# A change to a kernel

A Trainium2 kernel in raw Bass. Each change is traced through the code before it is run; then its result is given, and at the end why.

## The inputs

From the reference program:

~~~python
kernel_name = 'mk_prb_d1_jaxref_r4_e54384'
_drawn_inputs = setup_inputs
def setup_inputs(seed: int=0):
    np.random.seed(seed)
    _w = jnp.asarray
    def _L0_attn_setup():
        import jax, jax.numpy as jnp
        import numpy as np
        NUM_HEADS = 16
        ROPE_BASE = 10000.0
        def _rotate_half(x):
            xr = x.reshape(*x.shape[:-1], -1, 2)
            x1, x2 = (xr[..., 0], xr[..., 1])
            return jnp.stack((-x2, x1), axis=-1).reshape(x.shape)
        def _rope(x):
            hd = x.shape[-1]
            n = x.shape[-2]
            inv_freq = 1.0 / ROPE_BASE ** (jnp.arange(0, hd, 2, dtype=jnp.float32) / hd)
            freqs = jnp.outer(jnp.arange(n, dtype=jnp.float32), inv_freq)
            freqs = jnp.repeat(freqs, 2, axis=-1)
            return x * jnp.cos(freqs) + _rotate_half(x) * jnp.sin(freqs)
        key = jax.random.key(seed)
        k0, k1, k2 = jax.random.split(key, 3)
        B, N, D = (2, 512, 256)
        X = jax.random.normal(k0, (B, N, D), jnp.float32)
        Wqkv = jax.random.normal(k1, (D, 3 * D), jnp.float32) * D ** (-0.5)
        Wout = jax.random.normal(k2, (D, D), jnp.float32) * D ** (-0.5)
        bout = jnp.zeros((D,), jnp.float32)
        return {'X': X, 'Wqkv': Wqkv, 'Wout': Wout, 'bout': bout}
    _L0_attn_in = _L0_attn_setup()
    def _L0_ffn_setup():
        import jax, jax.numpy as jnp
        import numpy as np
        NUM_TRUE = 8
        NUM_NULL = 2
        NUM_EXPERTS = NUM_TRUE + NUM_NULL
        TOP_K = 2
        key = jax.random.key(seed)
        k0, k1, k2 = jax.random.split(key, 3)
        B, S, D = (4, 512, 256)
        inputs = jax.random.normal(k0, (B, S, D), dtype=jnp.float32)
        gate_w = jax.random.normal(k1, (NUM_EXPERTS, D), dtype=jnp.float32) * 0.02
        gate_b = jnp.zeros((NUM_EXPERTS,), dtype=jnp.float32)
        expert_w = jax.random.normal(k2, (NUM_TRUE, D, D), dtype=jnp.float32) * 0.02
        expert_b = jnp.zeros((NUM_TRUE, D), dtype=jnp.float32)
        return {'inputs': inputs, 'gate_w': gate_w, 'gate_b': gate_b, 'expert_w': expert_w, 'expert_b': expert_b}
    _L0_ffn_in = _L0_ffn_setup()
    _d = {'L0_attn_X': _L0_attn_in['X'], 'L0_attn_Wqkv': _L0_attn_in['Wqkv'], 'L0_attn_Wout': _L0_attn_in['Wout'], 'L0_attn_bout': _L0_attn_in['bout'], 'L0_ffn_gate_w': _L0_ffn_in['gate_w'], 'L0_ffn_gate_b': _L0_ffn_in['gate_b'], 'L0_ffn_expert_w': _L0_ffn_in['expert_w'], 'L0_ffn_expert_b': _L0_ffn_in['expert_b']}
    _x0 = _d['L0_attn_X']
    _d['L0_attn_X'] = jax.random.normal(jax.random.fold_in(jax.random.key(seed), 1), (2, 2048, 256), dtype=_x0.dtype)
    del _x0
    return _d
def setup_inputs(seed=0):
    import zlib
    import numpy as np
    out = dict(_drawn_inputs(seed))
    spreads = {'L0_attn_bout': (0.0, 0.1), 'L0_ffn_gate_b': (0.0, 0.1), 'L0_ffn_expert_b': (0.0, 0.1)}
    factors = {}
    for name, (base, spread) in spreads.items():
        noise = np.random.default_rng([zlib.crc32(name.encode()), seed]).standard_normal(out[name].shape)
        drawn = base * np.exp(spread * noise) if base else spread * noise
        out[name] = jnp.asarray(drawn.astype(out[name].dtype))
    for name, factor in factors.items():
        out[name] = (out[name] * factor).astype(out[name].dtype)
    return out
~~~

## The kernel

This version passes the check below. Parts that the changes do not touch are left out, as marked.

~~~python
from contextlib import ExitStack
import numpy as np
import concourse.bass as bass
from concourse import mybir
ALU = mybir.AluOpType
ACT = mybir.ActivationFunctionType
AX = mybir.AxisListType
F32 = mybir.dt.float32
BF16 = mybir.dt.bfloat16
U32 = mybir.dt.uint32
F16 = mybir.dt.float16
P = 128
B, N, D = 2, 2048, 256
HEADS, HD = 16, 16
EXPERTS, GATES = 8, 10
# ... lines 16 to 18 left out
TT = N // P
TILES = B * TT
CH = 512
CT = CH // P
CHUNKS = N // CH
QKT = 2 * D // P
HG = 4
GROUPS = B * HEADS // HG
# ... lines 27 to 29 left out
SIDES = 2
PAIRS = HG // SIDES
ROW0 = P // SIDES
PR = 3 * HD
MR = 2
# ... lines 35 to 38 left out
ONE = 1
# ... lines 40 to 42 left out
def load_heads(engine, qk_s, into, of, parts, chunks, g, done):
    for a in range(SIDES):
        hs = slice(a * PAIRS, (a + 1) * PAIRS)
        for n, p in enumerate(parts):
            for odd in range(2):
                at = a * ROW0 + n * HD + odd * (HD // 2)
                engine.dma_start(into[at:at + HD // 2, chunks, :, :].rearrange("r c q n -> r c (q n)"),
                                 qk_s[of, p, chunks, odd, g, :, hs, :].rearrange("c d q n -> d c (q n)")).then_inc(done, 16)
Q_PARTS, K_PARTS = (0, 0, 1), (0, 1, 0)
LOADS = 3 * SIDES * 2
def project(nc, x, wqk, wvg, we, be, bout, gb, cos, sin, qk_s, v_s, we_s, be_s, xd, ys, acc, xn, escale, idx, unscale, etab, bo,
            hot, ge, eye, later, identf, identh, lane, number, at, Qs, Ks):
    with ExitStack() as ctx:
        sb = lambda n, s, d=F32: ctx.enter_context(nc.sbuf_tensor(n, s, d))
        sems = []
        def sem(n):
            sems.append(ctx.enter_context(nc.semaphore(n)))
            return sems[-1]
# ... lines 61 to 108 left out
        psT = ctx.enter_context(nc.psum_tensor("psT", [P, 2, CH], F32))
        psQ = ctx.enter_context(nc.psum_tensor("psQ", [P, 2, CH], F32))
        psV = ctx.enter_context(nc.psum_tensor("psV", [P, CT, CH], F32))
        x_in = [ctx.enter_context(nc.semaphore(f"x_in{i}")) for i in range(B * CHUNKS)]
        w2_in = [ctx.enter_context(nc.semaphore(f"w2_in{i}")) for i in range(2)]
        be_in = ctx.enter_context(nc.semaphore("be_in"))
# ... lines 115 to 158 left out
        tables = sem("tables")
# ... lines 160 to 164 left out
        LAST = NB * CHUNKS - 1
        block = ctx.enter_context(nc.Block())
        @block.sync
        def _(sp):
            def load_x(s, into):
                j, b = divmod(s, NB)
                sp.dma_start(acc[:, b * TT + j * CT:b * TT + (j + 1) * CT, :],
# ... lines 172 to 185 left out
            for s in range(4, NB * CHUNKS):
# ... lines 187 to 194 left out
            def stores(s, j, b):
# ... lines 196 to 203 left out
            for j in range(CHUNKS):
                for b in range(NB):
                    e = 2 * j + b
                    sp.wait_ge(xn_ok, ONE + e + 1)
                    sp.dma_start(xd[(b * TT + j * CT) * P:(b * TT + (j + 1) * CT) * P, :].rearrange("(t p) d -> p t d", p=P),
                                 xn[:, b * TT + j * CT:b * TT + (j + 1) * CT, :]).then_inc(spare, 16)
                    stores(e, j, b)
# ... lines 211 to 213 left out
            for b in range(2):
                sp.wait_ge(v_stored[b], ONE + 16 * CHUNKS)
                sp.wait_ge(e_stored[b], ONE + 16 * EXPERTS // 2)
            for k in range(QKT):
                sp.wait_ge(part_stored[k], ONE + 16 * NB * CHUNKS)
# ... lines 219 to 221 left out
            sp.wait_ge(spare, ONE + 16 * (2 + NB * CHUNKS))
        @block.gpsimd
        def _(pool):
# ... lines 225 to 255 left out
            nc.gpsimd.iota(lane[:, :], pattern=[[1, P]], base=0, channel_multiplier=0,
                           allow_small_or_imprecise_dtypes=True).then_inc(tables, 1)
            for i in range(2):
                nc.gpsimd.iota(number[:, i * TT:(i + 1) * TT], pattern=[[P, TT]], base=-i * TT * P, channel_multiplier=1,
                               allow_small_or_imprecise_dtypes=True).then_inc(tables, 1)
# ... lines 261 to 266 left out
            nc.gpsimd.memset(identf[:, :], 0.0).then_inc(pool_b, 1)
            nc.gpsimd.memset(identh[:, :], 0.0).then_inc(pool_b, 1)
            pool.wait_ge(pool_b, ONE + 4)
            for a in range(SIDES):
                rows = slice(a * ROW0, (a + 1) * ROW0)
                for i in range(2):
                    pool.wait_ge(const_b, ONE + 2 * (2 * a + i))
                    nc.gpsimd.affine_select(out=later[rows, i, :], in_=later[rows, i, :], compare_op=ALU.is_ge, fill=LOW,
                                            base=i * ROW0, pattern=[[-1, P]], channel_multiplier=1).then_inc(const_b, 1)
                    pool.wait_ge(const_b, ONE + 2 * (2 * a + i) + 1)
                    nc.gpsimd.affine_select(out=eye[rows, i, :], in_=eye[rows, i, :], compare_op=ALU.not_equal, fill=1.0,
                                            base=i * ROW0, pattern=[[-1, P]], channel_multiplier=1).then_inc(const_b, 1)
            pool.wait_ge(const_b, ONE + 4 * SIDES)
            for unit in (identf, identh):
                nc.gpsimd.affine_select(out=unit[:, :], in_=unit[:, :], compare_op=ALU.not_equal, fill=1.0, base=0,
                                        pattern=[[-1, P]], channel_multiplier=1).then_inc(const_b, 1)
            pool.wait_ge(const_b, ONE + 4 * SIDES + 2)
# ... lines 284 to 301 left out
            for j in range(CHUNKS):
# ... lines 303 to 315 left out
        def _(act):
# ... lines 317 to 323 left out
            def copy_v(s, j, b):
# ... lines 325 to 330 left out
                nc.scalar.activation(lg[:, bass.ds(b * TT + j * CT, CT), :], psV[:, :, D:D + GATES], ACT.Copy,
                                     scale=g_scale).then_inc(lg_ok, 1)
            def normal_x(s, j, b):
                act.wait_ge(less_ok, ONE + s + 1)
                for t in range(CT):
                    tile = j * CT + b * TT + t
                    ins = nc.scalar.activation(xn[:, tile, :], acc[:, tile, :], ACT.Identity, bias=less[b][:, t:t + 1],
# ... lines 338 to 348 left out
            for parts, whole, cols, of in QKV_PARTS:
                nc.scalar.activation(parts[:, 0, :, cols], whole[:, :, cols], ACT.Copy, scale=wscale[:, of:of + 1]
# ... lines 351 to 383 left out
            for j in range(CHUNKS):
                body(j, j == 0, j == CHUNKS - 1)
# ... lines 386 to 391 left out
            load_heads(act, qk_s, Ks[0], 1, K_PARTS, slice(0, CHUNKS), 0, ahead_in)
            load_heads(act, qk_s, Qs[0], 0, Q_PARTS, slice(0, CHUNKS), 0, ahead_in)
        @block.vector
        def _(dve):
            def tile_of(j, b, t):
                return acc[:, bass.ds(j * CT + b * TT + t, 1), :].rearrange("p o d -> p (o d)")
# ... lines 398 to 418 left out
            def scales(at, cols, ps):
                nc.vector.tensor_reduce(wexp[:, cols], ps, AX.X, ALU.max).then_inc(w_step, 1)
                dve.wait_ge(w_step, ONE + at + 1)
                nc.vector.tensor_scalar_max(wexp[:, cols], wexp[:, cols], 1e-28).then_inc(w_step, 1)
                dve.wait_ge(w_step, ONE + at + 2)
                nc.vector.tensor_single_scalar(wexp[:, cols].bitcast(U32), wexp[:, cols].bitcast(U32), 0x7F800000,
                                               ALU.bitwise_and).then_inc(w_step, 1)
                dve.wait_ge(w_step, ONE + at + 3)
                nc.vector.tensor_scalar_mul(unscale[:, cols], wexp[:, cols], 2.0 ** -14 / XSCALE).then_inc(w_step, 1)
                nc.vector.tensor_scalar(wscale[:, cols].bitcast(U32), wexp[:, cols].bitcast(U32), -1.0,
                                        float((2 * 127 + 14) << 23), ALU.mult, ALU.add).then_inc(w_step, 1)
            def max_qkv():
                for whole, cols, of in ((wqk_sb, slice(0, 2 * D), OF_QK), (wvg_sb, slice(0, D), OF_V),
                                        (wvg_sb, slice(D, D + GATES), OF_G)):
                    ins = nc.vector.tensor_reduce(wmax[:, of:of + 1], whole[:, :, cols], AX.XY, ALU.max,
# ... lines 434 to 438 left out
            def scale_qkv():
# ... lines 440 to 443 left out
                for n, (parts, whole, cols, of) in enumerate(QKV_PARTS):
                    dve.wait_ge(wh_ok, ONE + n + 1)
                    nc.vector.scalar_tensor_tensor(out=parts[:, 1, :, cols], in0=whole[:, :, cols],
                                                   scalar=wscale[:, of:of + 1], in1=parts[:, 0, :, cols],
# ... lines 448 to 514 left out
            for j in range(CHUNKS):
                body(j, j == 0, j == CHUNKS - 1)
# ... lines 517 to 566 left out
            ahead = psV[:, 0, 0:TILES * EXPERTS].rearrange("p (t e) -> p t e", e=EXPERTS)
            dve.wait_ge(exp_ok, ONE + 1)
            step(nc.vector.tensor_tensor(lg[:, :, true], ahead, row(first[:, 0, :], EXPERTS), ALU.add))
# ... lines 570 to 583 left out
            step(nc.vector.tensor_copy(at[:, :, :], cut[:, :, :]))
# ... lines 585 to 591 left out
        def _(pe):
            def transposes(s, j, b):
                pe.wait_ge(xn_ok, ONE + s + 1)
                pe.wait_ge(xl_ok, ONE + KC * s)
                for k in range(KC):
                    for t in range(CT):
                        ins = pe.transpose(psT[:, k, t * P:(t + 1) * P], xn[:, j * CT + b * TT + t, k * P:(k + 1) * P],
# ... lines 599 to 605 left out
            def values(s, b):
                pe.wait_ge(lg_ok, ONE + s)
                for t in range(CT):
                    rows = slice(t * P, (t + 1) * P)
                    product(psV[:, t, 0:D + GATES], lambda x, w, k: xp[b][:, x, k, rows], lambda x, w, k: wvp[:, w, k, :]
                            ).then_inc(vg_ps, 1)
            def queries(s, b, q):
                pe.wait_ge(rope_ok[(q + 2) % QKT], ONE + s + q // 2)
                cols = slice(q * P, (q + 1) * P)
                product(psQ[:, q % 2, :], lambda x, w, k: wqp[:, w, k, cols], lambda x, w, k: xp[b][:, x, k, :]
# ... lines 616 to 639 left out
            for j in range(CHUNKS):
                body(j, j == CHUNKS - 1)
# ... lines 642 to 656 left out
def attend(nc, qk_s, v_s, we_s, be_s, xd, ys, wout, escale, idx, unscale, etab, Qs, Ks, Vs, xn, acc, hot, ge, eye, later, identf,
           identh, wo, on, wsel, bo, second, lane, number, at):
    with ExitStack() as ctx:
        sb = lambda n, s, d=F32: ctx.enter_context(nc.sbuf_tensor(n, s, d))
        sems = []
        def sem(n):
            sems.append(ctx.enter_context(nc.semaphore(n)))
            return sems[-1]
        pair = lambda n: [sem(f"{n}{i}") for i in range(2)]
        each = lambda n, m: [[sem(f"{n}{i}{c}") for c in range(m)] for i in range(2)]
        NPR = 4
# ... lines 668 to 679 left out
        minus = flat[:, 13 * CH:14 * CH].bitcast(F16).rearrange("p (q n) -> p q n", q=PAIRS)
        joined = [flat[:, (14 + i) * CH:(15 + i) * CH].bitcast(BF16).rearrange("p (a n) -> p a n", a=SIDES) for i in range(2)]
        probs = [sb(f"probs{i}", [P, HG, CH]) for i in range(NPR)]
        ones = sb("ones", [P, CH], F16)
        MQ = HG * CT
        KB = CHUNKS
        blk = sb("blk", [P, CHUNKS * MQ, KB])
        nm = sb("nm", [P, SIDES, MQ // SIDES])
# ... lines 688 to 698 left out
        SB = 3
        psS = ctx.enter_context(nc.psum_tensor("psS", [P, SB, CH], F32))
        psP = ctx.enter_context(nc.psum_tensor("psP", [P, 2, 2 * CH], F32))
        psO = ctx.enter_context(nc.psum_tensor("psO", [P, CH], F32))
# ... lines 703 to 705 left out
        m_in = each("m_in", CHUNKS)
        blank = ctx.enter_context(nc.semaphore("blank"))
        one_rows = sem("one_rows")
        s_ps = sem("s_ps")
        s_read = [sem(f"s_read{i}") for i in range(SB)]
# ... lines 711 to 714 left out
        HALVES = SIDES
        item_ps = pair("item_ps")
        item_ok = pair("item_ok")
# ... lines 718 to 720 left out
        lists_ok = sem("lists_ok")
        ids_step = sem("ids_step")
        ids_ok = sem("ids_ok")
        x_got = [ctx.enter_context(nc.semaphore(f"x_got{i}")) for i in range(2)]
        x_high = sem("x_high")
        x_split = sem("x_split")
        e_in = pair("e_in")
        y_stored = pair("y_stored")
        y_in = [ctx.enter_context(nc.semaphore(f"y_in{i}")) for i in range(2)]
        gate_step_b = sem("gate_step_b")
        bout_ok = sem("bout_ok")
        bt_ok = sem("bt_ok")
        ones_ok = sem("ones_ok")
        added = sem("added")
        minus_ok = sem("minus_ok")
        apart_ps = sem("apart_ps")
        apart_ok = sem("apart_ok")
        WALK = (3, 2, 0, 1)
        FREED = {2: 1, 1: 0}
        def tiles(c):
            whole = [(i / (CT * c - 1), i) for i in range(CT * c)]
            return [kt for _, kt in sorted(whole + [((d + 0.1) / CT, CT * c + d) for d in range(CT)])]
        units = [(c, kt) for c in WALK for kt in tiles(c)]
        NU = len(units)
        diag = [kt - CT * c if kt >= CT * c else None for c, kt in units]
        q0s = [0 if d is None else d * P for d in diag]
        ends = [u for u in range(NU) if u == NU - 1 or units[u + 1][0] != units[u][0]]
        HEAD = [i % SIDES * PAIRS + i // SIDES for i in range(HG)]
        PV0 = ONE + NPR
        DG = sum(d is not None for d in diag)
        MLOADS = 16 * SIDES
        def of_chunk(ahead, c):
            head, full = [], []
            for qt in range(c * CT, c * CT + CT):
                w = (qt % CT + 1) * P
                if 2 * w <= CH:
                    head.append(("q", ahead, qt, 0, PAIRS, c, w, True))
                else:
                    head += [("q", ahead, qt, p, 1, c, w, True) for p in range(PAIRS)]
                full += [("q", ahead, qt, p, 1, kc, CH, False) for kc in range(c) for p in range(PAIRS)]
# ... lines 761 to 763 left out
        def with_m(chunks, carried):
            seq = []
            for ahead, c in chunks:
                its = of_chunk(ahead, c)
# ... lines 768 to 770 left out
                carried = (ahead, c)
            return seq
        first_order = with_m([(1, 3), (1, 0)], None)
        JOINED = CHUNKS - 1
        joins = [x for x in first_order if x[0] == "q" and not x[7] and x[5] == 0]
        first_items = [x for x in first_order if not (x[0] == "q" and not x[7] and x[5] == 1)]
        NF = len(first_items)
        EG = MTILES_USED // 2 // 4
        PE_ORDER = {
# ... lines 780 to 790 left out
            "behind": (
# ... lines 792 to 803 left out
        def order_of(kind):
# ... lines 805 to 808 left out
            order, ns, nv, half, pairs = [], SB, 0, None, dict(x=0, y=0, r=0)
# ... lines 810 to 827 left out
            assert not queue and not outs and nv == NU and ns == NU * HG + (SB if more else 0)
            assert kind != "experts" or pairs == dict(x=EG, y=EG, r=0)
            return order
        KINDS = ("plain", "route", "experts", "behind", "last")
        orders = {kind: order_of(kind) for kind in KINDS}
        KIND = ["plain", "route"] + ["experts"] * 4 + ["behind", "last"]
        def is_item(order, at):
            x = order[at]
            return x[0] in "mor" or x[0] == "q" and any(y[:-1] == x[:-1] for y in order[:at])
        lists = {kind: [x for at, x in enumerate(orders[kind]) if is_item(orders[kind], at)] for kind in KINDS}
        NI = {kind: len(lists[kind]) for kind in KINDS}
        assert all(NI[kind] % 2 == 0 for kind in ("plain", "route", "experts", "behind"))
# ... lines 840 to 844 left out
        for i in range(SB):
            NTH["s", 0, 0, i] = len(NTH)
        for g in range(GROUPS):
            for x in orders[KIND[g]]:
                if x[0] == "s":
                    NTH[("s", g) + x[1:] if x[1] < NU else ("s", g + 1, 0, x[2])] = len(NTH)
                elif x[0] in "xy":
                    NTH[x[0], EG * (g - 2) + x[1]] = len(NTH)
        def wait_read(engine, k):
            engine.wait_ge(s_read[k % SB], ONE + k // SB + 1)
        BEFORE = [sum(NI[kind] // 2 for kind in KIND[:g]) for g in range(GROUPS)]
        def uses(g, n):
            return BEFORE[g] + (NF + n) // 2
        def pair_of(g, i):
            return (EG * (g - 2) + i) % 2, (EG * (g - 2) + i) // 2
# ... lines 860 to 866 stand in the diff
            HC = CHUNKS // 2
            def load_q(g, r, half):
                load_heads(sp, qk_s, Qs[r], 0, Q_PARTS, slice(half * HC, (half + 1) * HC), g, q_in[r][half])
            def load_k(g, r, half):
                load_heads(sp, qk_s, Ks[r], 1, K_PARTS, slice(half * HC, (half + 1) * HC), g, k_in[r][half])
            def load_v(g, r, half):
                ts = slice(half * HC * CT, (half + 1) * HC * CT)
                w = g % (HEADS // HG) * HG * VW
                sp.dma_start(Vs[r][:, ts, :], v_s[g // (HEADS // HG), :, ts, w:w + HG * VW]).then_inc(v_in[r], 16)
            def load(g, r, half):
# ... lines 877 to 879 left out
            def store_m(slot, count, turn, r, c):
                sp.wait_ge(item_ok[slot], ONE + count + 1)
                for a in range(SIDES):
                    sp.dma_start(Qs[r][a * ROW0 + PR:a * ROW0 + PR + MR, c, :, :].rearrange("r q n -> r (q n)"),
                                 nmT[turn % 2][a * MROWS // SIDES:(a + 1) * MROWS // SIDES, :]).then_inc(m_in[r][c], 16)
# ... lines 885 to 895 left out
            for r in range(2):
                for a in range(SIDES):
                    sp.dma_start(Ks[r][a * ROW0 + PR:a * ROW0 + PR + MR, :, :, :].rearrange("r c q n -> r (c q) n"),
                                 ones[0:MR, :].unsqueeze(1).to_broadcast([MR, CHUNKS * PAIRS, CH])
# ... lines 900 to 902 left out
            n = first_items.index(("m", 1, 3))
# ... lines 904 to 907 left out
            for g in range(GROUPS):
# ... lines 909 to 911 left out
                for at, x in enumerate(order):
# ... lines 913 to 921 left out
                    elif x[0] == "pv" and x[1] in ends and units[x[1]][0] in FREED and g < GROUPS - 2:
                        u = x[1]
                        sp.wait_ge(pv_ok, PV0 + NU * g + u + 1)
# ... lines 925 to 931 left out
                    n += is_item(order, at)
            sp.wait_ge(wo_in, ONE + 16)
        @block.gpsimd
        def _(pool):
            for every in sems:
                pool.sem_inc(every, PV0 if every is pv_ok else ONE)
            def mask(g, u):
                for h in range(HG):
                    wait_read(pool, NTH["s", g, u, h])
                v = probs[u % NPR][:, :, q0s[u]:q0s[u] + P]
# ... lines 942 to 951 left out
            def tables(n):
                nc.gpsimd.tensor_scalar(at_row[:, n, :], lane[:, :], at[:, 1, n:n + 1], None, ALU.is_equal
                                        ).then_inc(lists_ok, 1)
                t = n % TILES
                nc.gpsimd.tensor_scalar(at_tile[:, n, :], lane[:, 0:MTILES], at[:, 0, n:n + 1], number[:, t:t + 1],
                                        ALU.is_equal, ALU.mult).then_inc(lists_ok, 1)
# ... lines 958 to 961 left out
                                                 ).then_inc(x_got[n % 2], 16)
            def split(n):
                pool.wait_ge(x_got[n % 2], 16 * 2 * (n // 2 + 1))
                if n >= 2:
                    pool.wait_ge(s_ps, ONE + NTH["x", n - 2] + 1)
                rows = xt[n % 2].rearrange("p t d -> p (t d)")
                nc.gpsimd.tensor_copy(xs[n % 2][:, 0, :], rows).then_inc(x_high, 1)
                pool.wait_ge(x_high, ONE + n + 1)
                nc.gpsimd.tensor_tensor(xs[n % 2][:, 1, :], rows, xs[n % 2][:, 0, :], ALU.subtract).then_inc(x_split, 1)
                if n + 2 < MTILES_USED // 2:
# ... lines 972 to 978 stand in the diff
                    split(0)
                for x in [("s", 0, i) for i in range(SB)] + orders[KIND[g]]:
                    if x[0] == "s" and x[2] == HG - 1 and x[1] < NU:
                        u = x[1]
                        if diag[u] is not None:
# ... lines 984 to 990 stand in the diff
                        if g == 1 and u == ends[1]:
                            pool.wait_ge(ids_ok, ONE + 1)
                            for i in range(2):
                                nc.gpsimd.memset(bt[i], 0.0).then_inc(bt_ok, 1)
                            for n in range(2):
                                fetch(n)
                        if (g, u) in fetched:
                            passed(g, u)
                            if fetched[g, u] == (0, 0):
                                for i in range(2):
                                    pool.wait_ge(y_stored[i], ONE + 16 * EG * 2)
                                    pool.wait_ge(e_in[i], ONE + 16 * LOADS_E * EG * 2)
                            elif fetched[g, u] == (0, 1):
                                pool.wait_ge(pv_ok, PV0 + NU * g)
# ... lines 1005 to 1010 left out
        def _(act):
            exp_scale = act.alloc_register("exp_scale")
            act.reg_load(exp_scale, escale[0:1, 0:1].bitcast(U32))
            def body(g):
                    order = orders[KIND[g]]
                    def copy_out(n):
                        act.wait_ge(pv_ok, PV0 + NU * g + ends[n] + 1)
                        act.wait_ge(r_ok, ONE + max(CHUNKS * g + n - 1, 0))
                        nc.scalar.copy(ot[n % 2][:, :], psO[:, :]).then_inc(o_copied, 1)
                    def probabilities(u, i):
                        h, k, q0 = HEAD[i], NTH["s", g, u, i], q0s[u]
                        if i == 0:
                            act.wait_ge(pv_ok, PV0 + NU * g + u + 1 - NPR)
                        act.wait_ge(s_ps, ONE + k + 1)
                        nc.scalar.activation(probs[u % NPR][:, h, q0:CH], psS[:, k % SB, q0:CH], ACT.Exp,
                                             scale=exp_scale).then_inc(s_read[k % SB], 1)
                        if i == HG - 1 and u - COPY_LAG in ends:
                            copy_out(ends.index(u - COPY_LAG))
                        if i == HG - 1 and u == NU - 1:
                            copy_out(CHUNKS - 1)
                    for i in range(SB):
                        probabilities(0, i)
                    for x in order:
                        if x[0] == "s" and x[1] < NU:
                            probabilities(x[1], x[2])
                        elif x[0] in "xy":
                            k = NTH[x[0], EG * (g - 2) + x[1]]
                            buf, before = pair_of(g, x[1])
                            act.wait_ge(s_ps, ONE + k + 1)
                            if x[0] == "x":
                                nc.scalar.copy(xT[buf].rearrange("p w n -> p (w n)"), psS[:, k % SB, :].bitcast(F16)
                                               ).then_inc(s_read[k % SB], 1)
                            else:
                                act.wait_ge(y_stored[buf], ONE + 16 * before)
                                nc.scalar.copy(yt[buf], psS[:, k % SB, :]).then_inc(s_read[k % SB], 1)
            for a in range(SIDES):
                rows = slice(a * ROW0, a * ROW0 + PR)
# ... lines 1048 to 1057 stand in the diff
                body(g)
        @block.vector
        def _(dve):
            MS = 3
            def parts(turn, c, waits):
                at = MS * turn
                for slot, count in waits:
                    dve.wait_ge(item_ok[slot], ONE + count + 1)
                halves = nmp[:, 0:MROWS].rearrange("p (a i m) -> p a i m", a=SIDES, i=MR)
                nc.vector.tensor_reduce(nm[:, :, :].rearrange("p a m -> p (a m)"), blk[:, c * MQ:(c + 1) * MQ, :], AX.X,
                                        ALU.max, negate=True).then_inc(m_step, 1)
                dve.wait_ge(m_step, ONE + at + 1)
                nc.vector.tensor_scalar_mul(halves[:, :, 0, :], nm[:, :, :], MSCALE).then_inc(m_step, 1)
                dve.wait_ge(m_step, ONE + at + 2)
                nc.vector.scalar_tensor_tensor(out=halves[:, :, 1, :], in0=nm[:, :, :], scalar=MSCALE,
                                               in1=halves[:, :, 0, :], op0=ALU.mult, op1=ALU.subtract
                                               ).then_inc(m_step, 1)
            def reduce(item, slot):
                qt, p, np_, kc, w = item[2:7]
                row = qt // CT * MQ + p * CT + qt % CT
                if np_ == 1:
                    out = blk[:, row:row + MQ // SIDES + 1:MQ // SIDES, kc]
                    src = psP[:, slot, :].rearrange("p (a n) -> p a n", a=SIDES)[:, :, 0:w]
                else:
                    out = blk[:, row:row + (HG - 1) * CT + 1:CT, kc]
                    src = psP[:, slot, :].rearrange("p (a q n) -> p (a q) n", a=SIDES, q=PAIRS)[:, :, 0:w]
# ... lines 1084 to 1090 stand in the diff
                                                         in1=apart(n)[:, a, :], scale=1.0, scalar=LOW, op0=ALU.add,
                                                         op1=ALU.max, accum_out=blk[:, row, 0:1])
                ins.then_inc(item_ok[slot], 1)
            def turned(slot, turn):
                nc.vector.tensor_copy(nmT[turn % 2][:, :], psP[0:MROWS, slot, :].bitcast(F16)[:, 0:P]).then_inc(item_ok[slot], 1)
            def normalise(j, r, n, c, slot):
                at = CHUNKS * (2 * j + r) + n
                t = psP[:, slot, 0:CH].rearrange("p (t h w) -> p t h w", t=CT, h=HG)
                nc.vector.reciprocal(rs[:, n % 2, :, :], t[:, :, :, HD]).then_inc(r_ok, 1)
                dve.wait_ge(r_ok, ONE + at + 1)
                dst = on[:, bass.ds(j, 1), c * CT:(c + 1) * CT, r * GR:(r + 1) * GR].rearrange("p o t (h w) -> p (o t) h w", h=HG)
                nc.vector.tensor_tensor(dst, t[:, :, :, 0:HD],
                                        rs[:, n % 2, :, :].unsqueeze(3).to_broadcast([P, CT, HG, HD]), ALU.mult
                                        ).then_inc(item_ok[slot], 1)
# ... lines 1105 to 1110 left out
            for n, item in enumerate(first_items):
                dve.wait_ge(item_ps[n % 2], ONE + HALVES * (n // 2 + 1))
                if item[0] == "m":
                    turned(n % 2, 0)
                    continue
                if item in joins:
                    reduce_joined(item, n % 2, joins.index(item))
                else:
                    reduce(item, n % 2)
                c = item[2] // CT
                if not any(x[0] == "q" and x[2] // CT == c for x in first_items[n + 1:]):
                    parts((3, 0).index(c), c, [(k % 2, k // 2) for k in (n - 1, n)])
            def list_rows(i, slot, count):
                ps = psP[:, slot, 0:MTILES]
                if i == 0:
                    nc.vector.tensor_copy(listed, ps).then_inc(item_ok[slot], 1)
                    dve.wait_ge(item_ok[slot], ONE + count + 1)
                    dve.sem_inc(carrier, 1)
                    return
                nc.vector.tensor_tensor(listed, ps, listed, ALU.add).then_inc(item_ok[slot], 1)
                dve.wait_ge(item_ok[slot], ONE + count + 1)
# ... lines 1132 to 1170 left out
            def add_first():
                dve.wait_ge(y_in[0], 16 * TILES)
                dve.wait_ge(bout_ok, ONE + TILES)
                for t in range(TILES):
                    nc.vector.scalar_tensor_tensor(out=acc[:, t, :], in0=xn[:, t, :], scalar=wsel[:, 0, t:t + 1],
                                                   in1=acc[:, t, :], op0=ALU.mult, op1=ALU.add).then_inc(added, 1)
            for g in range(GROUPS):
# ... lines 1178 to 1181 left out
                for n, item in enumerate(items):
                    slot = slot_of(n)
                    dve.wait_ge(item_ps[slot], ONE + HALVES * (uses(g, n) + 1))
                    if item[0] == "r":
                        list_rows(item[1], slot, uses(g, n))
                    elif item[0] == "q":
                        reduce(item, slot)
                        key = (item[1], item[2] // CT)
# ... lines 1190 to 1193 left out
                    elif item[0] == "m":
                        ahead, c = item[1:]
# ... lines 1196 to 1203 left out
                        turned(slot, M_TURN[item[1:]])
                    else:
                        normalise(j, r, WALK.index(item[2]), item[2], slot)
# ... lines 1207 to 1210 left out
        def _(pe):
            def sides(rows):
                return [slice(a * ROW0, a * ROW0 + rows) for a in range(SIDES)]
            def scores_q(item, a, slot, r):
                qt, p0, np_, kc, w, last = item[2:8]
                t, rows, all_rows = qt % CT, slice(a * ROW0, a * ROW0 + PR), slice(a * ROW0, (a + 1) * ROW0)
                for p in range(p0, p0 + np_):
                    at = a * CH + (p - p0) * (CH // np_)
                    ins = pe.matmul(psP[:, slot, at:at + w], Qs[r][rows, qt // CT, p, t * P:(t + 1) * P],
                                    Ks[r][rows, kc, p, 0:w], start=True, stop=True)
                    for i in range(2 if last else 0):
                        ins = pe.matmul(psP[:, slot, at + w - P:at + w], eye[all_rows, i, :], later[all_rows, i, :],
                                        start=False, stop=True, skip_group_check=True)
                ins.then_inc(item_ps[slot], 1)
            def turn_m(slot, turn):
                pe.wait_ge(m_step, ONE + 3 * (turn + 1))
                pe.sem_inc(carrier, 1)
                pe.transpose(psP[:, slot, :].bitcast(F16)[:, 0:P], nmp[:, :], identh[:, :]
                             ).then_inc(item_ps[slot], HALVES)
            def arrived(count, r, of_q, of_k):
                count -= r == 0
                for half in of_q:
                    pe.wait_ge(q_in[r][half], ONE + 16 * LOADS * count)
                for half in of_k:
                    pe.wait_ge(k_in[r][half], ONE + 16 * LOADS * count)
            def scores_apart(item, n):
# ... lines 1237 to 1249 stand in the diff
                if item[0] == "m":
                    turn_m(n % 2, 0)
# ... lines 1252 to 1259 stand in the diff
                rows = slice(a * ROW0, a * ROW0 + PR + MR)
                if i == 0 and kt == 0:
                    pe.wait_ge(m_in[r][c], ONE + MLOADS * (j + 1))
                pe.wait_ge(s_read[k % SB], ONE + k // SB)
# ... lines 1264 to 1270 stand in the diff
                buf, _ = pair_of(g, x[1])
                n = NTH["x", EG * (g - 2) + x[1]]
                pe.wait_ge(s_read[n % SB], ONE + n // SB)
                pe.wait_ge(x_split, ONE + EG * (g - 2) + x[1] + 1)
                pe.sem_inc(carrier, 1)
                for w in range(2):
                    for k in range(KC):
                        for t in range(2):
                            at_k = w * CH + (2 * k + t) * P
                            ins = pe.transpose(psS[:, n % SB, :].bitcast(F16)[:, at_k:at_k + P],
                                               xs[buf][:, w, t * D + k * P:t * D + (k + 1) * P], identh[:, :])
                ins.then_inc(s_ps, 1)
            def list_rows(i, slot):
                pe.wait_ge(lists_ok, ONE + 2 * TILES * (i + 1))
                for t in range(TILES):
                    ins = pe.matmul(psP[:, slot, 0:MTILES], at_row[:, i * TILES + t, :], at_tile[:, i * TILES + t, :],
                                    start=(t == 0), stop=(t == TILES - 1))
                ins.then_inc(item_ps[slot], HALVES)
            def expert(buf, bank):
                todo = [(w0, w1, k) for w0, w1 in ((0, 0), (0, 1), (1, 0)) for k in range(KC)]
                for t in range(2):
                    for n, (w0, w1, k) in enumerate(todo):
                        at_k, of = (2 * k + t) * P, (KC * w1 + k) * D
                        pe.matmul(psS[:, bank, t * D:(t + 1) * D], xT[buf][:, w0, at_k:at_k + P],
                                  wt[2 * buf + t][:, of:of + D], start=(n == 0), stop=False)
# ... lines 1296 to 1301 stand in the diff
                    def pv(u):
                        c, kt = units[u]
                        q0, end = q0s[u], u in ends
                        if diag[u] is None:
                            for h in range(HG):
                                wait_read(pe, NTH["s", g, u, h])
                        else:
                            pe.wait_ge(masked, ONE + DG * g + sum(d is not None for d in diag[:u]) + 1)
                        if kt == 0:
                            pe.wait_ge(o_copied, ONE + CHUNKS * g + WALK.index(c))
                        for h in range(HG):
                            ins = pe.matmul(psO[h * VW:(h + 1) * VW, q0:CH], Vs[r][:, kt, h * VW:(h + 1) * VW],
                                            probs[u % NPR][:, h, q0:CH], start=(kt == 0), stop=end,
                                            tile_position=(0, h * VW))
                        ins.then_inc(pv_ok, 1)
                    pe.wait_ge(v_in[r], ONE + 16 * 2 * (j + 1))
                    n, here = 0, False
                    for at, x in enumerate(order):
                        if x[0] == "s":
                            if x[1] < NU:
                                scores(g, j, r, x[1], x[2])
                            else:
                                scores(g + 1, j + r, 1 - r, 0, x[2])
# ... lines 1325 to 1330 stand in the diff
                            continue
                        if x[0] == "y":
                            of_x, of_y = NTH["x", EG * (g - 2) + x[1]], NTH["y", EG * (g - 2) + x[1]]
                            buf, before = pair_of(g, x[1])
                            wait_read(pe, of_x)
                            pe.wait_ge(e_in[buf], ONE + 16 * LOADS_E * (before + 1))
                            pe.wait_ge(ones_ok, ONE + 1)
                            pe.wait_ge(s_read[of_y % SB], ONE + of_y // SB)
                            expert(buf, of_y % SB)
                            continue
                        slot = slot_of(n)
# ... lines 1342 to 1344 left out
                        pe.wait_ge(item_ok[slot], ONE + uses(g, n))
                        if x[0] == "q":
                            scores_q(x, x[-1], slot, r ^ x[1])
                        elif x[0] == "m":
                            turn_m(slot, 4 * g + M_TURN[x[1:]])
                        elif x[0] == "r":
                            list_rows(x[1], slot)
                        else:
                            pe.wait_ge(o_copied, ONE + CHUNKS * g + WALK.index(x[2]) + 1)
                            for t in range(CT):
                                ins = pe.transpose(psP[:, slot, t * P:(t + 1) * P], ot[WALK.index(x[2]) % 2][:, t * P:(t + 1) * P],
                                                   identf[:, :])
                            ins.then_inc(item_ps[slot], HALVES)
# ... lines 1358 to 1363 stand in the diff
        aT = [ctx.enter_context(nc.sbuf_tensor(f"aT{i}", [P, KC, P], F32)) for i in range(2)]
        psT = ctx.enter_context(nc.psum_tensor("psT_c", [P, 4, CH], F32))
        ps = ctx.enter_context(nc.psum_tensor("ps", [P, 4, CH], F32))
        t_ps = sem("t_ps")
        t_ok = sem("t_ok")
        o_ps = sem("o_ps")
        o_add = sem("o_add")
        o_out = sem("o_out")
        y_add = sem("y_add")
# ... lines 1373 to 1383 stand in the diff
                if t >= 4:
                    pe.wait_ge(t_ok, t - 3)
                for k in range(KC):
                    ins = pe.transpose(psT[:, t % 4, k * P:(k + 1) * P], on[:, t // TT * KC + k, t % TT, :], ident[:, :])
                ins.then_inc(t_ps, 1)
            turn(0)
            for t in range(TILES):
                if t + 1 < TILES:
                    turn(t + 1)
                pe.wait_ge(t_ok, t + 1)
                if t >= 4:
                    pe.wait_ge(o_add, t - 3)
# ... lines 1396 to 1406 left out
        def _(dve):
            for t in range(TILES):
                nc.vector.scalar_tensor_tensor(out=acc[:, t, :], in0=second(t), scalar=wsel[:, 1, t:t + 1],
                                               in1=acc[:, t, :], op0=ALU.mult, op1=ALU.add).then_inc(y_add, 1)
                dve.wait_ge(o_ps, t + 1)
                dve.wait_ge(y_add, t + 1)
                nc.vector.tensor_tensor(acc[:, t, :], ps[:, t % 4, 0:D], acc[:, t, :], ALU.add).then_inc(o_add, 1)
def build(nc, x, wqk, wvg, wout, bout, gb, we, be, cos, sin, out):
    qk_s = nc.dram_tensor("qk_scratch", [2, NP, CHUNKS, 2, GROUPS, HD // 2, HG, CH], F16, kind="Internal").ap()
    v_s = nc.dram_tensor("v_scratch", [B, P, TT, HEADS * VW], F32, kind="Internal").ap()
# ... lines 1417 to 1420 left out
    with ExitStack() as ctx:
        sb = lambda n, s, d=F32: ctx.enter_context(nc.sbuf_tensor(n, s, d))
        acc = sb("acc", [P, TILES, D])
# ... lines 1424 to 1434 left out
        Qs = [sb("Qs0", [P, CHUNKS, PAIRS, CH], F16)]
        Ks = [sb("Ks0", [P, CHUNKS, PAIRS, CH], F16)]
        number = sb("number", [P, TILES])
        at = sb("at", [P, 2, 2 * TILES])
        identf = sb("identf", [P, P])
        identh = sb("identh", [P, P], F16)
        project(nc, x, wqk, wvg, we, be, bout, gb, cos, sin, qk_s, v_s, we_s, be_s, xd, ys, acc, xn, escale, idx, unscale, etab,
                bo, hot, ge, eye, later, identf, identh, lane, number, at, Qs, Ks)
        Qs.append(sb("Qs1", [P, CHUNKS, PAIRS, CH], F16))
        Ks.append(sb("Ks1", [P, CHUNKS, PAIRS, CH], F16))
        Vs = [sb(f"Vs{i}", [P, TT, HG * VW]) for i in range(2)]
        on = sb("on", [P, B * KC, TT, P])
# ... lines 1447 to 1449 left out
        def second(t):
            if t >= 24:
                return rest[:, t - 24, :]
            place = (Qs[0][:, :, :, :].rearrange("p c a n -> p (c a n)").bitcast(F32),
                     Ks[0][:, :, :, :].rearrange("p c a n -> p (c a n)").bitcast(F32),
                     Vs[0][:, :, :].rearrange("p t w -> p (t w)"))[t // 8]
            return place[:, t % 8 * D:(t % 8 + 1) * D]
        attend(nc, qk_s, v_s, we_s, be_s, xd, ys, wout, escale, idx, unscale, etab, Qs, Ks, Vs, xn, acc, hot, ge, eye, later, identf,
               identh, wo, on, wsel, bo, second, lane, number, at)
        output(nc, wo, identf, acc, on, wsel, second, out)
# ... lines 1460 to 1490 left out
~~~

## The check

Each version is built for the chip and then run in the instruction-level simulator with its race detector on. The run must end, and the outputs must be finite and agree with the reference within bounds. A version can fail by a data race, a semaphore race, a deadlock, NaN or inf, wrong values, a read of memory that it has not written, or a refusal by the build. The simulator fills memory that was never written with NaN and refuses most reads of bytes that still belong to an earlier tile.

## Change 1, to the kernel above

~~~diff
--- before.py
+++ after.py
@@ -860,7 +860,9 @@
         LOADS_E = 4
         SPOTS = [u for u in range(NU) if units[u][0] >= 2 or units[u][0] == 1 and u < ends[3] - 1]
         def apart(n):
-            return probs[NPR - 1][:, n % 2 * SIDES:(n % 2 + 1) * SIDES, :]
+            return probs[n // 2][:, n % 2 * SIDES:(n % 2 + 1) * SIDES, :]
+        def apart_bank(n, a):
+            return psS[:, a, :] if n % 2 == 0 else (psS[:, SIDES, :], psO[:, :])[a]
         block = ctx.enter_context(nc.Block())
         @block.sync
         def _(sp):
@@ -972,7 +974,9 @@
                     pool.wait_ge(x_split, ONE + n + 1)
                     fetch(n + 2)
             fetched = {(6 + i, SPOTS[t + 2]): (t, i) for i in range(2) for t in range(TILES)}
-            for n in range(TILES):
+            FRONT = 26
+            behind = iter(range(FRONT, 2 * TILES))
+            for n in range(FRONT):
                 tables(n)
             for g in range(GROUPS):
                 if g == 2:
@@ -984,7 +988,8 @@
                             mask(g, u)
                         if g == 0 and u in SPOTS[:TILES]:
                             passed(g, u)
-                            tables(TILES + SPOTS.index(u))
+                            for n in range(2 if 10 <= SPOTS.index(u) < 10 + TILES - FRONT else 1):
+                                tables(next(behind))
                         if g in (3, 4) and u in SPOTS[:TT]:
                             t = (g - 3) * TT + SPOTS.index(u)
                             nc.gpsimd.tensor_tensor(acc[:, t, :], acc[:, t, :], bo[:, :], ALU.add).then_inc(bout_ok, 1)
@@ -1048,10 +1053,11 @@
                 nc.scalar.activation(minus[rows, :, :], Qs[0][rows, JOINED, :, :], ACT.Copy, scale=-1.0).then_inc(minus_ok, 1)
             for n in range(len(joins)):
                 act.wait_ge(apart_ps, ONE + HALVES * (n + 1))
-                if n >= 2:
-                    at = first_items.index(joins[n - 2])
-                    act.wait_ge(item_ok[at % 2], ONE + at // 2 + 1)
-                nc.scalar.activation(apart(n), psS[:, 0:SIDES, :], ACT.Relu).then_inc(apart_ok, 1)
+                if n % 2 == 0:
+                    nc.scalar.activation(apart(n), psS[:, 0:SIDES, :], ACT.Relu).then_inc(apart_ok, SIDES)
+                else:
+                    for a in range(SIDES):
+                        nc.scalar.activation(apart(n)[:, a, :], apart_bank(n, a), ACT.Relu).then_inc(apart_ok, 1)
             for at in (first_items.index(x) for x in joins[-2:]):
                 act.wait_ge(item_ok[at % 2], ONE + at // 2 + 1)
             for g in range(GROUPS):
@@ -1084,7 +1090,7 @@
                 nc.vector.tensor_reduce(out, src, AX.X, ALU.max).then_inc(item_ok[slot], 1)
             def reduce_joined(item, slot, n):
                 qt, p = item[2], item[3]
-                dve.wait_ge(apart_ok, ONE + n + 1)
+                dve.wait_ge(apart_ok, ONE + SIDES * (n + 1))
                 for a in range(SIDES):
                     row = qt // CT * MQ + (a * PAIRS + p) * CT + qt % CT
                     ins = nc.vector.tensor_tensor_reduce(out=joined[slot][:, a, :], in0=psP[:, slot, a * CH:(a + 1) * CH],
@@ -1237,13 +1243,14 @@
                 qt, p = item[2], item[3]
                 cols = slice(qt % CT * P, (qt % CT + 1) * P)
                 pe.wait_ge(minus_ok, ONE + SIDES)
-                pe.wait_ge(apart_ok, ONE + n)
+                if n >= 2:
+                    pe.wait_ge(apart_ok, ONE + SIDES * (n - 1))
                 for a in range(SIDES):
                     rows = slice(a * ROW0, a * ROW0 + PR)
-                    pe.matmul(psS[:, a, :], Qs[0][rows, JOINED, p, cols], Ks[0][rows, 1, p, :], start=True, stop=False)
+                    pe.matmul(apart_bank(n, a), Qs[0][rows, JOINED, p, cols], Ks[0][rows, 1, p, :], start=True, stop=False)
                 for a in range(SIDES):
                     rows = slice(a * ROW0, a * ROW0 + PR)
-                    pe.matmul(psS[:, a, :], minus[rows, p, cols], Ks[0][rows, 0, p, :], start=False, stop=True
+                    pe.matmul(apart_bank(n, a), minus[rows, p, cols], Ks[0][rows, 0, p, :], start=False, stop=True
                               ).then_inc(apart_ps, 1)
             for n, item in enumerate(first_items):
                 pe.wait_ge(item_ok[n % 2], ONE + n // 2)
@@ -1252,8 +1259,9 @@
                     continue
                 for a in range(SIDES):
                     scores_q(item, a, n % 2, 0)
-                if item in joins:
-                    scores_apart(item, joins.index(item))
+                ahead = n - 2 if n in (2, 3) else joins.index(item) + 2 if item in joins else len(joins)
+                if ahead < len(joins):
+                    scores_apart(joins[ahead], ahead)
             def scores(g, j, r, u, i):
                 k, q0 = NTH["s", g, u, i], q0s[u]
                 (c, kt), a, p = units[u], i % SIDES, i // SIDES
@@ -1264,7 +1272,7 @@
                 pe.matmul(psS[:, k % SB, q0:CH], Ks[r][rows, kt // CT, p, kt % CT * P:(kt % CT + 1) * P],
                           Qs[r][rows, c, p, q0:CH], start=True, stop=True).then_inc(s_ps, 1)
             pe.wait_ge(one_rows, ONE + 16 * 2 * SIDES)
-            pe.wait_ge(apart_ok, ONE + len(joins))
+            pe.wait_ge(apart_ok, ONE + SIDES * len(joins))
             for i in range(SB):
                 scores(0, 0, 0, 0, i)
             def turn_x(g, x):
@@ -1296,6 +1304,9 @@
                     ins = pe.matmul(psS[:, bank, t * D:(t + 1) * D], one3[:, :], bt[buf][:, t * D // 2:(t + 1) * D // 2].bitcast(BF16),
                                     start=False, stop=True)
                 ins.then_inc(s_ps, 1)
+            def idle_products(n):
+                for i in range(n):
+                    pe.transpose(psS[:, i % SB, 0:P], identf[:, :], identf[:, :])
             def body(g):
                     j, r = divmod(g, 2)
                     order = orders[KIND[g]]
@@ -1325,6 +1336,8 @@
                             continue
                         if x[0] == "pv":
                             pv(x[1])
+                            if (g, x[1]) == (GROUPS - 1, NU - 1):
+                                idle_products(7)
                             continue
                         if x[0] == "x":
                             turn_x(g, x)
@@ -1358,6 +1371,7 @@
                         n += is_item(order, at)
             for g in range(GROUPS):
                 body(g)
+            idle_products(14)
 def output(nc, wo, ident, acc, on, wsel, second, out):
     with ExitStack() as ctx:
         sem = lambda n: ctx.enter_context(nc.semaphore(n))
@@ -1373,11 +1387,12 @@
         block = ctx.enter_context(nc.Block())
         @block.sync
         def _(sp):
-            for c in range(TILES // CT):
-                sp.wait_ge(o_add, CT * (c + 1))
-                sp.dma_start(out[c // CHUNKS, c % CHUNKS * CH:(c % CHUNKS + 1) * CH, :]
-                             .rearrange("(t p) d -> p t d", p=P), acc[:, c * CT:(c + 1) * CT, :]).then_inc(o_out, 16)
-            sp.wait_ge(o_out, 16 * TILES // CT)
+            stores = [(c * CT, CT) for c in range(TILES // CT - 1)] + [(TILES - CT + t, 1) for t in range(CT)]
+            for t, n in stores:
+                sp.wait_ge(o_add, t + n)
+                sp.dma_start(out[t // TT, t % TT * P:(t % TT + n) * P, :].rearrange("(t p) d -> p t d", p=P),
+                             acc[:, t:t + n, :]).then_inc(o_out, 16)
+            sp.wait_ge(o_out, 16 * len(stores))
         @block.tensor
         def _(pe):
             def turn(t):
~~~

### Trace

1. The diff, hunk by hunk.
 - `apart(n)` moves from `probs[3]` to `probs[n // 2]`. The new `apart_bank` gives psS banks 0 and 1 for even n, psS bank 2 and psO for odd n.
 - Pool: `tables(n)` is split into 26 in front and the rest from `behind`.
 - Act: the `item_ok` wait goes, odd joins are copied in two pieces, and `apart_ok` rises by 2 per join.
 - DVE: the `apart_ok` threshold is doubled.
 - PE: `scores_apart` runs two joins ahead, with new waits and banks. The wait before `scores` is doubled.
 - PE: `idle_products` is added, 7 and 14 transposes into psS.
 - Output: the last chunk is stored as four tiles, and the `o_out` total changes.

2. Join count. `joins` holds full items with kc 0. For chunk 3, qt is 12..15 and p is 0..1, which gives 8; chunk 0 has no full items. `n // 2` is 0..3 and NPR is 4. Join 0 takes `probs[0]` planes 0:2, join 1 takes planes 2:4, and join 7 takes `probs[3]` planes 2:4. No plane is used twice, so the removed Act wait guarded a reuse that no longer exists.

3. Do the later exponentials overwrite `probs[0]` before DVE has read it? Act still waits `item_ok[at % 2]` for `joins[-2:]` before any `body`. DVE handles joins 0..5 before those two, and its queue is strict FIFO. That wait covers every plane.

4. PSUM banks. psS has 3, psP 4 and psO 1, eight in all, and nothing is added. Join 0 writes psS 0 and 1; join 1 writes psS 2 and psO; join 2 writes psS 0 and 1 again. For n=2 PE waits `apart_ok >= ONE + 2`, one inc of SIDES from join 0. For n=3 it is ONE+4, after both pieces of join 1. For n=7 it is ONE+12, joins 0..5. Act reads one parity while PE writes the other, so the banks differ. Side a=0 (rows from 0) and side a=1 (rows from 64) always use different banks, so the row-tile rule of the Trainium skill's PSUM page is met. Each bank has one group, opened by `start=True` and finished by its second matmul.

5. Act and DVE counts. Act waits `apart_ps >= ONE + 2(n+1)`, and PE adds 2 per join in order. DVE waits ONE+2, ONE+4, up to ONE+16. All match the producers. The odd joins' Relu operands are `[P, CH]` fp32 reads of a single bank, legal for ScalarE.

6. Is every join issued once and before its consumer? If the head items come first, there are 6 (one each for qt 12 and 13, two each for qt 14 and 15). Then n=2 issues join 0, n=3 issues join 1, and join k issues k+2 up to 7. Joins 6 and 7 give 8 and 9, which are not below 8. The first joined item is n=6, where DVE needs only join 0. PE waits there on Act's copy of join 0, which needs nothing from DVE. No cycle appears. The return line of `of_chunk` is left out; a first join at n of 3 or less would break this.

7. Earlier operands. Moving joins 0 and 1 forward reads `Qs[0]`, `Ks[0]` and `minus` sooner. `load_heads` filled Qs[0] and Ks[0] in the project block, over all chunks. `minus_ok >= ONE + SIDES` still guards `minus`.

8. Start values. Pool adds ONE to every member of `sems` but `pv_ok`, and `minus_ok`, `apart_ps`, `apart_ok` come last. The old wait `apart_ok >= ONE + 0` also proved that pool had reached `apart_ps` and `apart_ok`. Could Act's wait for 3 on `apart_ps` now be met by three PE increments (two of join 0, one of join 1) without pool's? `minus_ok >= ONE + 2` proves only pool's increment of `minus_ok`. PE reaches join 0 after `item_ok[0] >= ONE + 1`, so DVE has finished item 0. Whether DVE had first waited on a pool signal issued after that loop stands in left-out lines. The printed lines neither close this ordering nor show it open. In time, pool's increments stand at the very start, while PE has three items of scores and a DVE reduction first.

9. `psO` afterwards. The first `pv` writes psO after PE passed `apart_ok >= ONE + 16`, so Act's last odd copy is complete. The same wait frees psS for `scores(0, ...)`.

10. Tables. `behind` is 26..63, 38 entries. There are 32 spots in group 0, and indices 10..15 take two: 26 + 6*2 = 38. The iterator ends exactly. `lists_ok` still rises by 2 per table in ascending n. `list_rows` waits ONE+64 and ONE+128, reached by the end of group 0; the route group comes after it. Tables 26..31 are only written later, before that wait.

11. Idle transposes. Does a transpose hit a psS bank that Act still reads? The last unit is c=1. In `tiles(1)` the largest key is 1.0, kt=3, a whole tile, so `pv(NU-1)` runs four `wait_read` calls. Four consecutive last numbers over three banks cover all of psS. `copy_out` reads psO, a different bank. `identf` is written long before; input and output are both fp32. Nothing reads the result. The output block's PE writes follow in PE order, before any read gated by `t_ps`.

12. Output stores. `stores` is (0,4)..(24,4), then (28,1)..(31,1), 11 entries. Waits are o_add 4..28, then 29..32. `out[t // 16, t % 16 * 128 ...]` for t=28 gives batch 1, rows 1536:1664, and t=31 ends at 2048. The final wait is 176 = 16*11. DVE updates only tiles not yet sent.

13. Weighing. Banks, counts, aliases and shapes close. The riskiest new access is PE's early write of join n into banks of join n-2, closed by `pe.wait_ge(apart_ok, ONE + SIDES * (n - 1))`. What remains is the lost initial ordering in step 8, a possible semaphore race that the printed lines do not establish. The forecast is a pass with that reservation.

Verdict before the run: it passes the check (chance of passing: 75 in 100).

### Result

The version failed with a semaphore race.

~~~text
SemaphoreRace: Activation (I-5586) waits for semaphore $228 apart_ps >= 3, which can be met by Pool (I-3927) (incremented it to 1), PE (I-10482) (incremented it to 2), PE (I-10483) (incremented it to 3) and also by PE (I-10482) (incremented it to 2), PE (I-10483) (incremented it to 3), PE (I-10494) (incremented it to 4), PE (I-10495) (incremented it to 5): on hardware the wait may pass after either.
~~~

## Trying a fix

Step 8 found this: Act's join 0 wait, `apart_ps >= 3`, counts Pool's start increment (I-3927) and PE's I-10482 and I-10483. Join 1's I-10494 and I-10495 can replace Pool's. Restoring an `apart_ok >= ONE` wait at join 0 orders every PE increment after Pool's.

~~~diff
--- before.py
+++ after.py
@@ -1244,6 +1244,5 @@
                 cols = slice(qt % CT * P, (qt % CT + 1) * P)
                 pe.wait_ge(minus_ok, ONE + SIDES)
-                if n >= 2:
-                    pe.wait_ge(apart_ok, ONE + SIDES * (n - 1))
+                pe.wait_ge(apart_ok, ONE + SIDES * max(n - 1, 0))
                 for a in range(SIDES):
                     rows = slice(a * ROW0, a * ROW0 + PR)
~~~

Pool raises `apart_ps` before `apart_ok`, so the wait for ONE at join 0 puts all of PE's `apart_ps` increments after Pool's. It also puts Act's `apart_ok` increments after Pool's start value. Pool raises both without waiting, so no deadlock arises, and joins 0 and 1 still run ahead. Thresholds from join 2 on stay equal. The remaining risk is a second fault in left-out lines, such as an alias of `probs` or `at_row`. Chance of passing: 84 in 100.

The patched version passed the check.

The run confirms that the restored wait closes the reported race; the patched version was not run on a chip. It cures the fault with a real order and keeps joins 0 and 1 ahead. It gives up only that join 0's products may start before Pool's start loop reaches `apart_ok`. Join 1's wait repeats join 0's, so one `pe.wait_ge(apart_ok, ONE)` before the `first_items` loop would likely serve too; that was not run.

## Why change 1 failed

The deciding rule is how a wait for at least a count treats an increment that it did not count. Such an increment is safe when it is ordered after the wait, or after the increments that were counted. Before the change, join 1 waited `apart_ok >= ONE + 1`, so it followed Act's copy of join 0 and hence the wait. After the change, join 1's increments are ordered neither after Act's wait nor after Pool's start increment, which that wait counts; they follow only join 0's.

On a chip no wrong data follows. The Trainium skill's TensorE page says matmuls complete in program order, so both sets contain the whole of join 0. A late Pool increment only makes the wait stricter. The checker alone objects.

The trace in hindsight. Step 8 found a way to meet Act's wait without Pool and then left it open: "the printed lines neither close this ordering nor show it open". It went looking for an indirect path through DVE and leaned on time ("pool's increments stand at the very start"), which is no order. The diff itself removed the printed link, `pe.wait_ge(apart_ok, ONE + n)`. That evidence deserved the verdict, yet step 13 ranked it below a pass.

Step 5, "All match the producers", added totals with Pool's one assumed present and did not ask which subsets reach 3. Step 4 did the same for `apart_ok >= ONE + 2`: without Pool, join 0's 2 and one piece of join 1 also reach 3. That is likely the same fault, though the message does not name it. In the patched version the wait at join 0 puts Act's copies after Pool's start value of `apart_ok`, so it covers both semaphores.

To carry over. When a change lets a producer run a round ahead on a semaphore whose starting value another engine adds, list every subset of increments that reaches the threshold. A subset without the starting increment is harmless if the extra increments in it are ordered after the wait, or after every increment that the wait counted, the starting one included. Where the producer's increments are all on one engine's matmuls, which complete in program order, that engine's wait ahead of the extra ones gives the second order if it proves the starting increment or a later one of the same loop; an earlier one, such as that of `minus_ok`, proves nothing about it.
